# A change to a kernel

A Trainium2 kernel in raw Bass. Each change is traced through the code before it is run; then its result is given, and at the end why.

## The inputs

The reference program's inputs, by name, type and shape:

~~~text
L0_attn_u: float32 [8, 512, 128]
L0_attn_dt: float32 [64]
L0_attn_A: float32 [64]
L0_attn_Bmat: float32 [128, 64]
L0_attn_C: float32 [64, 128]
L0_attn_D: float32 [128]
L0_attn_norm_w: float32 [128]
L0_ffn_w_red: float32 [128, 16]
L0_ffn_wg: float32 [8, 16]
L0_ffn_W1: float32 [8, 128, 256]
L0_ffn_b1: float32 [8, 256]
L0_ffn_W2: float32 [8, 256, 128]
L0_ffn_b2: float32 [8, 128]
L0_c: float32 [8, 128]
L0_wmod: float32 [128, 768]
L1_attn_Wq: float32 [1024, 128]
L1_attn_Wk: float32 [1024, 128]
L1_attn_Wv: float32 [1024, 128]
L1_attn_Wlr: float32 [32, 128]
L1_attn_Wbeta: float32 [32, 128]
L1_attn_Wo: float32 [128, 1024]
L1_attn_W_in_init: float32 [1, 64, 16, 64]
L1_attn_W_out_init: float32 [1, 64, 16, 64]
L1_ffn_Wg: float32 [128, 8]
L1_ffn_W1: float32 [8, 128, 512]
L1_ffn_b1: float32 [8, 512]
L1_ffn_W2: float32 [8, 512, 128]
L1_ffn_b2: float32 [8, 128]
L1_c: float32 [8, 128]
L1_wmod: float32 [128, 768]
~~~

## The kernel

This version passes the check below. Parts that the changes do not touch are left out, as marked.

~~~python
from contextlib import ExitStack
import concourse.bass as bass
from concourse import mybir
ALU = mybir.AluOpType
ACT = mybir.ActivationFunctionType
AX_X = mybir.AxisListType.X
F32 = mybir.dt.float32
BF16 = mybir.dt.bfloat16
I32 = mybir.dt.int32
ds = bass.ds
P = 128
B, L, C = 8, 512, 128
BP = B // 2
CH = 64
NC = L // CH
T = BP * NC
W8 = NC * C
S = 64
G = 16
E = 8
F0 = 256
F1 = 512
CAP = 256
H, D = 16, 64
HP = H // 2
HD = H * D
TILES0 = T + E
GRP = 4
SLOTS1 = E * CAP
LN_EPS, RMS_EPS = 1e-5, 1e-6
BASE_LR, BASE_WD = 0.001, 0.9
SA, CA, GA, SB, CB, GB = range(6)
class Chain:
    def __init__(self, eng, sem):
        self.eng, self.sem, self.base, self.k = eng, sem, 0, 0
    def link(self, ins):
        ins.then_inc(self.sem, 1)
        self.k += 1
        self.eng.wait_ge(self.sem, self.base + self.k)
    def enter(self, i, per):
        self.outer, self.per = self.base + self.k, per
        self.base, self.k = self.outer + i * per, 0
    def leave(self, n):
        assert self.k == self.per, (self.k, self.per)
        self.base, self.k = self.outer + n * self.per, 0
def program(nc, A):
    ctx = ExitStack()
    with ctx:
        def sb(name, shape, dt=F32):
            return ctx.enter_context(nc.sbuf_tensor(name, shape, dt))
        def sem(name):
            return ctx.enter_context(nc.semaphore(name))
# ... lines 53 to 57 left out
        hT = sb("hT", [P, (T + 1) * P])
        w_qkv = sb("w_qkv", [P, 3 * HD])
        w_o = sb("w_o", [P, HP * C])
        w_init = sb("w_init", [P, 3 * HP * P])
        small = sb("small", [P, 512])
        masks = sb("masks", [P, 4 * P], BF16)
        before, before_own, all_ones, own_ones = (masks[:, n * P:(n + 1) * P] for n in range(4))
# ... lines 65 to 68 left out
        arena = sb("arena", [P, 27648])
        def view(at, n, dt=F32):
            v = arena[:, at:at + n]
            return v if dt is F32 else v.bitcast(dt)
# ... lines 73 to 76 left out
        ps = [ctx.enter_context(nc.psum_tensor(f"ps{i}", [P, 1024], F32)) for i in range(4)]
# ... lines 78 to 138 left out
        h_dram = [nc.dram_tensor(f"h_rows{f}", (B * L, C), F32, kind="Internal").ap() for f in range(2)]
        o_dram = nc.dram_tensor("o_rows", (TILES0 * P, C), F32, kind="Internal").ap()
        y_dram = nc.dram_tensor("y_rows", (P + 2 * B * L, C), F32, kind="Internal").ap()
# ... lines 142 to 147 left out
        vT = view(2048, 1024)
        k_tok, v_tok = view(3072, 1024), view(4096, 1024)
        zs = view(5120, 2048)
        prob = view(7168, 2048)
        p_tok, pa, g_tok = view(9216, 1024), view(10240, 1024), view(11264, 1024)
        oT = view(12288, 1024)
        th = [view(13312 + 1024 * u, 1024) for u in range(2)]
        w_dec = view(15360, 4096)
        w_in, w_out, w_outT = view(19456, 2048), view(21504, 2048), view(23552, 2048)
        wd = view(25600, 1024)
        lr = view(26624, 1024)
# ... lines 159 to 171 left out
        a1_w, sel_made, wlb_in = sem("a1_w"), sem("sel_made"), sem("wlb_in")
        rt_mm, rt_tanh, rt_sum, rt_spread, rt_wd, rt_lr, rt_cred = (sem("rt_" + n) for n in ("mm", "tanh", "sum", "spread", "wd", "lr", "cred"))
        pe_z, pe_a, pe_vt, pe_kt, pe_pv, pe_pq, pe_pk, pe_pt, pe_o, pe_gout, pe_y, pe_gin, pe_wt = (
            sem("pe_" + n) for n in ("z", "a", "vt", "kt", "pv", "pq", "pk", "pt", "o", "gout", "y", "gin", "wt"))
        win_set, wout_set = sem("win_set"), sem("wout_set")
        z_centered, z_summed, pk_norm, silu_done, g_done, wout_new, y_scaled, win_new = (
            sem(n) for n in ("z_centered", "z_summed", "pk_norm", "silu_done", "g_done", "wout_new", "y_scaled", "win_new"))
        z_exp, vT_out, tanh_out, vtok_out, ktok_out, ptok_out, oT_out, woutT_out = (
            sem(n) for n in ("z_exp", "vT_out", "tanh_out", "vtok_out", "ktok_out", "ptok_out", "oT_out", "woutT_out"))
        pq_norm, v_scaled, k_scaled, dec_done, x_added = (sem(n) for n in ("pq_norm", "v_scaled", "k_scaled", "dec_done", "x_added"))
# ... lines 182 to 197 left out
        def tiles(ap, i, n=NC):
            return ap[:, ds(i * (n * C), n * C)].rearrange("p (t c) -> p t c", c=C)
        def mod_of(l, bp, j):
            return mod[l][:, ds(bp * (6 * C) + j * C, C)]
        def over_tiles(ap, n=NC):
            return ap.unsqueeze(1).to_broadcast([P, n, C])
        def finish(eng, n):
            eng.drain().then_inc(phase_end, 1)
            eng.wait_ge(phase_end, 5 * n)
        def apart(eng):
            eng.sem_inc(passed, 1)
        @block.sync
        def _(sp):
# ... lines 211 to 219 left out
            for be in range(2):
                half = slice(be * S, be * S + S)
                sp.dma_start(dt2[half], col(A["L0_attn_dt"])).then_inc(a0_in, 16)
                sp.dma_start(a2[half], col(A["L0_attn_A"])).then_inc(a0_in, 16)
                sp.dma_start(cmat[half], A["L0_attn_C"]).then_inc(a0_in, 16)
            sp.dma_start(bmat, A["L0_attn_Bmat"]).then_inc(a0_in, 16)
            sp.dma_start(normw, col(A["L0_attn_norm_w"])).then_inc(a0_in, 16)
            sp.dma_start(d_bc, row(A["L0_attn_D"]).to_broadcast([P, C])).then_inc(a0_in, 16)
            for n, w in enumerate(("Wq", "Wk", "Wv")):
                sp.dma_start(w_qkv[:, n * HD:(n + 1) * HD], A[f"L1_attn_{w}T"]).then_inc(a1_w, 16)
            sp.dma_start(w_o[:, :].rearrange("r (p c) -> r p c", c=C),
                         A["L1_attn_WoT"].rearrange("(p r) c -> r p c", r=P)).then_inc(a1_w, 16)
            sp.wait_ge(consts_made, 1)
            w3 = w_init[:, :].rearrange("r (k p c) -> r k p c", k=3, c=P)
            for k, n in enumerate(("W_inT", "W_out", "W_outT")):
                for h in range(2):
                    half = slice(h * D, h * D + D)
                    sp.dma_start(w3[half, k, :, half], A[n].rearrange("(p h) r c -> h r p c", h=2)[h]).then_inc(a1_w, 16)
            finish(sp, 1)
            finish(sp, 2)
            def store_h(f, k):
                with sp.Fori(0, 2) as i:
                    for u in range(2):
                        bp = i * 2 + u
                        sp.wait_ge(h_ready, bp + (4 * k + 1))
                        sp.dma_start(h_dram[f][ds(bp * (NC * P), NC * P), :].rearrange("(t p) c -> p t c", p=P),
                                     h_st[u].rearrange("p (t c) -> p t c", c=C)).then_inc(h_stored[u], 16)
            sp.dma_start(w1a.rearrange("c (e f) -> c e f", e=E), A["L0_ffn_W1"].rearrange("e c f -> c e f")).then_inc(f0_w, 16)
            sp.dma_start(w2a.rearrange("r (e j c) -> r e j c", e=E, j=2),
                         A["L0_ffn_W2"].rearrange("e (j r) c -> r e j c", r=P)).then_inc(f0_w, 16)
            sp.dma_start(b1a, A["L0_ffn_b1"].rearrange("(a e) f -> a (e f)", a=1).to_broadcast([P, E * F0])).then_inc(f0_w, 16)
            sp.dma_start(b2a, A["L0_ffn_b2"].rearrange("(a e) f -> a (e f)", a=1).to_broadcast([P, E * C])).then_inc(f0_w, 16)
            sp.dma_start(wg_s[0:E, :], A["L0_ffn_wg"]).then_inc(gw, 16)
            sp.dma_start(wred_t[0:16, :], A["L0_ffn_w_redT"]).then_inc(gw, 16)
# ... lines 254 to 270 left out
            for n in range(2 * BP):
                r0 = P + n * NC * P
                sp.dma_start(y_dram[r0:r0 + NC * P, :].rearrange("(t p) c -> p t c", p=P),
                             hT[:, T * P:(T + 1) * P].unsqueeze(1).to_broadcast([P, NC, C])).then_inc(y_zeroed, 16)
            finish(sp, 9)
            sp.dma_start(wg1, A["L1_ffn_Wg"]).then_inc(gw, 16)
            sp.dma_start(b1t, A["L1_b1_cols"]).then_inc(f1_b, 16)
            sp.dma_start(b2b, A["L1_ffn_b2"].rearrange("(a e) f -> a (e f)", a=1).to_broadcast([P, E * C])).then_inc(f1_b, 16)
            def expert_weights(e, u):
                sp.dma_start(w1s[u], A["L1_ffn_W1"].rearrange("e c f -> (e c) f")[ds(e * C, C), :]).then_inc(f1_w[u], 16)
                sp.dma_start(w2s[u].rearrange("r (j c) -> r j c", j=4),
                             A["L1_ffn_W2"].rearrange("e f c -> (e f) c")[ds(e * F1, F1), :].rearrange("(j r) c -> r j c", r=P)
                             ).then_inc(f1_w[u], 16)
# ... lines 284 to 307 left out
        def _(pool):
# ... lines 309 to 340 left out
            def add_shift(l, k, j, f=None):
                with pool.Fori(0, 2) as i:
                    for u in range(2):
                        bp = i * 2 + u
                        pool.wait_ge(ln_scaled, bp + (4 * k + 1))
                        pool.wait_ge(h_turned, bp + (4 * k + 1))
                        if f is not None:
                            pool.wait_ge(h_stored[u], i * 16 + (32 * f + 16))
                        pool.tensor_tensor(h_st[u].rearrange("p (t c) -> p t c", c=C), tiles(xc, bp),
                                           over_tiles(mod_of(l, bp, j)), ALU.add).then_inc(h_ready, 1)
                        yield bp
# ... lines 352 to 360 left out
            finish(pool, 2)
            def gather_back(base):
                with pool.Fori(0, 2) as i:
                    for u in range(2):
                        bp = i * 2 + u
                        pool.wait_ge(back_used, bp + 1)
                        for t in range(NC):
                            pool.tensor_copy(idx_st[8 * u + t], slot_i[:, ds(bp * NC + t, 1)]).then_inc(pool_step2, 1)
                        pool.wait_ge(pool_step2, bp * NC + (base + NC))
                        apart(pool)
                        for t in range(NC):
# ... lines 372 to 400 left out
            pool.affine_select(out=sel[0:64, :].rearrange("k (i p h m) -> k i p h m", i=2, p=HP, h=2),
                               in_=sel[0:64, :].rearrange("k (i p h m) -> k i p h m", i=2, p=HP, h=2),
                               compare_op=ALU.not_equal, fill=1.0, base=-2 * H,
                               pattern=[[-H, 2], [-2, HP], [-1, 2], [0, D]], channel_multiplier=1).then_inc(sel_made, 1)
            for bp in add_shift(1, 2, SA):
                pass
            finish(pool, 7)
            finish(pool, 8)
            pool.sem_inc(x_added, 1)
            with pool.Fori(0, BP) as bp:
                with pool.Fori(0, NC) as c:
                    t = bp * NC + c
                    pool.wait_ge(win_set, bp * 2 + 2)
                    pool.wait_ge(wout_set, bp * 4 + 4)
                    for be in range(2):
                        pool.wait_ge(win_new, t * 2 + (be + 1))
                        pool.wait_ge(wout_new, t * 2 + (be + 1))
                        for k, w in enumerate((w_in, w_out)):
                            last = pool.tensor_tensor(
                                w_dec[:, (2 * k + be) * 1024:(2 * k + be + 1) * 1024].rearrange("r (p c) -> r p c", c=P),
                                w[:, be * 1024:(be + 1) * 1024].rearrange("r (p c) -> r p c", c=P),
                                wd[:, ds(t * 32 + (16 * be + 8 * k), HP)].unsqueeze(2).to_broadcast([P, HP, P]), ALU.mult)
                        last.then_inc(dec_done, 1)
                    pool.wait_ge(z_summed, t * 2 + 2)
                    z4 = zs.rearrange("r (e p k n) -> r e p k n", e=2, p=HP, k=2)
                    r4 = z_rec.rearrange("r (e p k) -> r e p k", e=2, p=HP)
                    pool.tensor_tensor(prob[:, 0:1024].rearrange("r (p e n) -> r e p n", e=2, n=CH), z4[:, :, :, 0, :],
                                       r4[:, :, :, 0].unsqueeze(3).to_broadcast([P, 2, HP, CH]), ALU.mult).then_inc(pq_norm, 1)
                    for buf, at, ready, done in ((v_tok, H, vtok_out, v_scaled), (k_tok, 0, ktok_out, k_scaled)):
                        pool.wait_ge(ready, t + 1)
                        b3 = buf.rearrange("r (h d) -> r h d", d=D)
                        pool.tensor_tensor(b3, b3, lr[:, ds(t * 32 + at, H)].unsqueeze(2).to_broadcast([P, H, D]),
                                           ALU.mult).then_inc(done, 1)
                    pool.wait_ge(y_scaled, t + 1)
                    pool.tensor_tensor(x_sb[:, ds(t * C, C)], x_sb[:, ds(t * C, C)], y_gated, ALU.add).then_inc(x_added, 1)
            finish(pool, 9)
            for bp in add_shift(1, 3, SB, f=1):
                pass
            finish(pool, 10)
# ... lines 440 to 442 left out
            def fetch_rows(e, u):
                pool.wait_ge(x_turned, e + (TILES0 // GRP + 1))
                for t in range(2):
                    pool.tensor_copy(idx_st[2 * u + t], ids_i[:, ds(e + E * t, 1)]).then_inc(pool_step2, 1)
                pool.wait_ge(pool_step2, e * 2 + (n0 + 2))
                apart(pool)
                for t in range(2):
                    pool.indirect_dma_start(gx1[u][:, t * C:(t + 1) * C], None, h_dram[1][:, :],
                                            bass.IndirectOffsetOnAxis(ap=idx_st[2 * u + t], axis=0),
                                            bounds_check=B * L - 1, oob_is_err=False).then_inc(gathered[u], 16)
# ... lines 453 to 489 left out
        def _(act):
# ... lines 491 to 503 left out
            def squares_and_std(k):
                with act.Fori(0, BP) as i:
                    act.wait_ge(ln_centered, i + (4 * k + 1))
                    act.activation(tiles(sq, i), tiles(xc, i), ACT.Square).then_inc(ln_squared, 1)
                act.wait_ge(ln_var, 4 * (k + 1))
                act.activation(rstd, var, ACT.Sqrt, bias=ln_eps, scale=1.0 / C).then_inc(ln_std, 1)
# ... lines 510 to 524 left out
            def out_of_turn(k):
                with act.Fori(0, 2) as i:
                    for u in range(2):
                        bp = i * 2 + u
                        act.wait_ge(h_turned, bp + (4 * k + 3))
                        act.activation(hT_st[u], ps[u][:, :], ACT.Copy).then_inc(hT_ready, 1)
            act.wait_ge(gw, 33)
            act.activation(wg_n[0:E, 0:1], wg_t[0:E, 0:1], ACT.Sqrt).then_inc(gw, 1)
# ... lines 533 to 544 left out
            with act.Fori(0, 2) as i:
                for u in range(2):
                    bp = i * 2 + u
                    act.wait_ge(h_turned, bp + (2 * BP + 3))
                    act.activation(hT[:, ds(bp * W8, W8)], ps[u][:, :], ACT.Copy).then_inc(hT_ready, 1)
            finish(act, 7)
            with act.Fori(0, 4) as i:
# ... lines 552 to 557 left out
            act.wait_ge(pe_pv, 1)
            act.activation(vT, ps[0][:, :], ACT.Copy).then_inc(vT_out, 1)
            act.wait_ge(pe_pq, 1)
            act.activation(th[0], ps[1][:, :], ACT.Tanh, scale=0.5).then_inc(tanh_out, 1)
            act.wait_ge(pe_pk, 1)
            act.activation(th[1], ps[2][:, :], ACT.Tanh, scale=0.5).then_inc(tanh_out, 1)
            with act.Fori(0, BP) as bp:
                act.wait_ge(woutT_out, bp * (2 * NC) + 2)
                for be in range(2):
                    for k, w in ((1, w_out), (2, w_outT)):
                        act.activation(w[:, be * 1024:(be + 1) * 1024], w_init[:, k * 1024:(k + 1) * 1024],
                                       ACT.Copy).then_inc(wout_set, 1)
                with act.Fori(0, NC) as c:
                    t = bp * NC + c
                    for be in range(2):
                        z = zs[:, be * 1024:(be + 1) * 1024]
                        act.wait_ge(z_centered, t * 2 + (be + 1))
                        act.activation(z, z, ACT.Exp, scale=0.5).then_inc(z_exp, 1)
                    act.wait_ge(pe_vt, t + 1)
                    act.activation(v_tok, ps[3][:, :], ACT.Copy).then_inc(vtok_out, 1)
                    act.wait_ge(pe_pv, t + 2)
                    act.activation(vT, ps[0][:, :], ACT.Copy).then_inc(vT_out, 1)
                    act.wait_ge(pe_kt, t + 1)
                    act.activation(k_tok, ps[3][:, :], ACT.Copy).then_inc(ktok_out, 1)
                    act.wait_ge(pe_pq, t + 2)
                    act.activation(th[0], ps[1][:, :], ACT.Tanh, scale=0.5).then_inc(tanh_out, 1)
                    act.wait_ge(pe_pk, t + 2)
                    act.activation(th[1], ps[0][:, :], ACT.Tanh, scale=0.5).then_inc(tanh_out, 1)
                    act.wait_ge(pe_pt, t + 1)
                    act.activation(p_tok, ps[3][:, :], ACT.Copy).then_inc(ptok_out, 1)
                    act.wait_ge(pe_o, t + 1)
                    act.activation(oT, ps[1][:, :], ACT.Copy).then_inc(oT_out, 1)
                    for be, bank in ((0, 0), (1, 3)):
                        act.wait_ge(pe_wt, t * 2 + (be + 1))
                        act.activation(w_outT[:, be * 1024:(be + 1) * 1024], ps[bank][:, :], ACT.Copy).then_inc(woutT_out, 1)
            finish(act, 9)
            squares_and_std(3)
            out_of_turn(3)
# ... lines 596 to 600 left out
            with act.Fori(0, E // 2) as i:
                for u in range(2):
                    e = i * 2 + u
                    act.wait_ge(h_mm, e + (TILES0 + 1))
                    for j in range(4):
                        last = act.activation(hg1[u][:, j * 256:(j + 1) * 256], ps[1 + u][:, j * 256:(j + 1) * 256],
                                              ACT.Gelu_apprx_tanh, bias=b1t[:, ds(e * 4 + j, 1)])
                    last.then_inc(hg_ready, 1)
            finish(act, 11)
            finish(act, 12)
        @block.vector
        def _(dve):
# ... lines 613 to 677 left out
            def logits_out(k, dst):
                with dve.Fori(0, 2) as i:
                    for u in range(2):
                        bp = i * 2 + u
                        dve.wait_ge(lg_mm, bp + (4 * k + 1))
                        dve.tensor_copy(dst[:, ds(bp * (NC * E), NC * E)], ps[2][:, u * 512:u * 512 + NC * E]).then_inc(lg_out, 1)
# ... lines 684 to 750 left out
            def add_bias1(g):
                of = [dve.value_load(t_exp_i[0:1, ds(g * GRP + t, 1)], min_val=0, max_val=E - 1) for t in range(GRP)]
                for t, e in enumerate(of):
                    dve.wait_ge(h_mm, g * GRP + (t // 2 * 2 + 2))
                    dve.tensor_tensor(hb[:, t * F0:(t + 1) * F0], ps[1][:, t * F0:(t + 1) * F0], b1a[:, ds(e * F0, F0)],
                                      ALU.add).then_inc(hb_ready, 1)
            def turned_out(g):
                dve.wait_ge(hg_turned, g + 1)
                dve.tensor_copy(hgT, ps[2][:, :]).then_inc(hgT_ready, 1)
            def add_bias2(g, u, n):
                of = [dve.value_load(t_exp_i[0:1, ds(g * GRP + t, 1)], min_val=0, max_val=E - 1) for t in range(GRP)]
                dve.wait_ge(o_stored[u], n * 16 + 16)
                dve.wait_ge(o_mm, g * GRP + GRP)
                for t, e in enumerate(of):
                    dve.tensor_tensor(o_st[u][:, t * C:(t + 1) * C], ps[3][:, t * C:(t + 1) * C], b2a[:, ds(e * C, C)],
                                      ALU.add).then_inc(o_ready, 1)
            def rows_out(g):
                dve.wait_ge(x_turned, g + 3)
                dve.tensor_copy(xg, ps[0][:, 0:GRP * C]).then_inc(xg_ready, 1)
# ... lines 770 to 807 left out
            dve.tensor_copy(rate_spread[0:32, :].rearrange("r (g n) -> r g n", n=CH),
                            rate_sums[0:32, :].unsqueeze(2).to_broadcast([32, 64, CH])).then_inc(rt_spread, 1)
            dve.wait_ge(rt_wd, 1)
            for k in range(2):
# ... lines 812 to 825 left out
            with dve.Fori(0, BP) as bp:
                dve.wait_ge(win_new, bp * (2 * NC) + 2)
                for be in range(2):
                    dve.tensor_copy(w_in[:, be * 1024:(be + 1) * 1024], w_init[:, 0:1024]).then_inc(win_set, 1)
                with dve.Fori(0, NC) as c:
                    t = bp * NC + c
# ... lines 832 to 849 left out
                    dve.tensor_tensor(prob[:, 1024:2048].rearrange("r (p e n) -> r e p n", e=2, n=CH), z4[:, :, :, 1, :],
                                      r4[:, :, :, 1].unsqueeze(3).to_broadcast([P, 2, HP, CH]), ALU.mult).then_inc(pk_norm, 1)
                    for j, bank in ((0, 1), (1, 0)):
                        dve.wait_ge(tanh_out, t * 2 + (j + 3))
                        dve.scalar_tensor_tensor(qk[:, j * 1024:(j + 1) * 1024], th[j], 1.0, ps[bank][:, :],
                                                 ALU.add, ALU.mult).then_inc(silu_done, 1)
                    h3 = lambda ap: ap.rearrange("r (h d) -> r h d", d=D)
                    dve.wait_ge(pe_a, t + 1)
                    dve.wait_ge(ptok_out, t + 1)
                    chain.link(dve.tensor_tensor(pa, p_tok, ps[2][:, :], ALU.mult))
                    chain.link(dve.tensor_reduce(s_sum, h3(pa), AX_X, ALU.add))
                    dve.tensor_tensor(h3(pa), h3(ps[2][:, :]), s_sum.unsqueeze(2).to_broadcast([P, H, D]), ALU.subtract
                                      ).then_inc(dve_step2, 1)
                    dve.wait_ge(dve_step2, t + 1)
                    dve.tensor_tensor(g_tok, pa, p_tok, ALU.mult).then_inc(g_done, 1)
                    def update(w, k, be, bank, done):
                        for h in range(2):
                            half = slice(h * D, h * D + D)
                            last = dve.tensor_tensor(
                                w[half, be * 1024:(be + 1) * 1024].rearrange("r (p c) -> r p c", c=P)[:, :, half],
                                w_dec[half, (2 * k + be) * 1024:(2 * k + be + 1) * 1024].rearrange("r (p c) -> r p c", c=P)[:, :, half],
                                ps[bank][half, :].rearrange("r (p c) -> r p c", c=P)[:, :, half], ALU.add)
                        last.then_inc(done, 1)
                    for be, bank in ((0, 0), (1, 3)):
                        dve.wait_ge(dec_done, t * 2 + (be + 1))
                        dve.wait_ge(pe_gout, t * 2 + (be + 1))
                        update(w_out, 1, be, bank, wout_new)
                    dve.wait_ge(pe_y, t + 1)
                    dve.wait_ge(x_added, t + 1)
                    dve.tensor_tensor(y_gated, ps[1][:, 0:C], mod_of(1, bp, GA), ALU.mult).then_inc(y_scaled, 1)
                    for be, bank in ((0, 2), (1, 1)):
                        dve.wait_ge(pe_gin, t * 2 + (be + 1))
                        update(w_in, 0, be, bank, win_new)
            chain.base = chain.outer + T * chain.per
            chain.k = 0
            finish(dve, 9)
# ... lines 886 to 960 left out
            def slot_rows_out(e):
                dve.wait_ge(x_turned, e + (TILES0 // GRP + 3))
                dve.tensor_copy(xg1, ps[0][:, 0:2 * C]).then_inc(xg_ready, 1)
            def results_out(e, u):
                dve.wait_ge(o1_free, e + 1)
                dve.wait_ge(o_mm, e + (TILES0 + 1))
                dve.tensor_tensor(o1_st[u].rearrange("p (t c) -> p t c", c=C),
                                  ps[3][:, u * 512:u * 512 + 2 * C].rearrange("p (t c) -> p t c", c=C),
                                  over_tiles(b2b[:, ds(e * C, C)], 2), ALU.add).then_inc(o_ready, 1)
# ... lines 970 to 991 left out
        def _(pe):
# ... lines 993 to 1006 left out
            def turn(u, bp, k, last_use):
                pe.wait_ge(h_ready, bp + (4 * k + 1))
                for t in range(NC):
                    mm = pe.transpose(ps[u][:, t * P:(t + 1) * P], h_st[u][:, t * C:(t + 1) * C], ident[:, :])
                mm.then_inc(h_turned, 1)
# ... lines 1012 to 1032 left out
            def turn_and_gate(k, f, w):
                with pe.Fori(0, 2) as i:
                    for u in range(2):
                        bp = i * 2 + u
                        turn(u, bp, k, None)
                        pe.wait_ge(hT_ready, bp + (4 * k + 1))
                        pe.wait_ge(lg_out, bp + (4 * f + 1))
                        for t in range(NC):
                            mm = pe.matmul(ps[2][:, u * 512 + t * E:u * 512 + (t + 1) * E], hT_st[u][:, t * P:(t + 1) * P], w,
                                           start=True, stop=True)
                        mm.then_inc(lg_mm, 1)
# ... lines 1044 to 1065 left out
            def turn_x(g, u, n):
                pe.wait_ge(gathered[u], n * (16 * GRP) + 16 * GRP)
                for t in range(GRP):
                    mm = pe.transpose(ps[0][:, t * P:(t + 1) * P], gx[u][:, t * C:(t + 1) * C], ident[:, :])
                mm.then_inc(x_turned, 1)
            def first_product(g):
                of = [pe.value_load(t_exp_i[0:1, ds(g * GRP + t, 1)], min_val=0, max_val=E - 1) for t in range(GRP)]
                pe.wait_ge(xg_ready, g + 1)
                for t, e in enumerate(of):
                    pe.matmul(ps[1][:, t * F0:(t + 1) * F0], xg[:, t * P:(t + 1) * P], w1a[:, ds(e * F0, F0)],
                              start=True, stop=True).then_inc(h_mm, 1)
            def turn_hidden(g):
                pe.wait_ge(hg_ready, g + 1)
                for t in range(2 * GRP):
                    mm = pe.transpose(ps[2][:, t * P:(t + 1) * P], hb[:, t * P:(t + 1) * P], ident[:, :])
                mm.then_inc(hg_turned, 1)
            def second_product(g):
                of = [pe.value_load(t_exp_i[0:1, ds(g * GRP + t, 1)], min_val=0, max_val=E - 1) for t in range(GRP)]
                pe.wait_ge(hgT_ready, g + 1)
                for t, e in enumerate(of):
                    for j in range(2):
                        mm = pe.matmul(ps[3][:, t * C:(t + 1) * C], hgT[:, (2 * t + j) * P:(2 * t + j + 1) * P],
                                       w2a[:, ds(e * F0 + j * C, C)], start=(j == 0), stop=(j == 1))
                    mm.then_inc(o_mm, 1)
# ... lines 1090 to 1114 left out
            with pe.Fori(0, 4) as i:
                for u in range(2):
                    n = i * 2 + u
                    pe.wait_ge(rt_sum, n + 1)
                    pe.matmul(ps[u][0:64, 0:512], w_lb, hT[:, ds(n * 512, 512)], start=True, stop=True).then_inc(rt_mm, 1)
            pe.wait_ge(rt_sum, 10)
            for n in range(2 * HP):
# ... lines 1122 to 1128 left out
            mm.then_inc(rt_lr, 1)
            pe.sem_inc(win_new, 2)
            pe.sem_inc(wout_new, 2)
            pe.sem_inc(woutT_out, 2)
            finish(pe, 8)
            def project(j, bank, at, done):
                for p in range(HP):
                    mm = pe.matmul(ps[bank][:, p * P:(p + 1) * P], w_qkv[:, j * HD + p * P:j * HD + (p + 1) * P],
                                   hT[:, ds(at, P)], start=True, stop=True)
                mm.then_inc(done, 1)
            def turn_pairs(src, bank, done):
                for p in range(HP):
                    mm = pe.transpose(ps[bank][:, p * P:(p + 1) * P], src(p), ident[:, :])
                mm.then_inc(done, 1)
            def gradient(left, right, be, bank, done):
                half = slice(be * CH, be * CH + CH)
                for p in range(HP):
                    c = slice(p * P, (p + 1) * P)
                    mm = pe.matmul(ps[bank][:, c], left[half, c], right[half, c], start=True, stop=True)
                mm.then_inc(done, 1)
            pe.wait_ge(a1_w, 16 * 10)
            project(2, 0, 0, pe_pv)
            project(0, 1, 0, pe_pq)
            project(1, 2, 0, pe_pk)
            pe.wait_ge(vT_out, 1)
            with pe.Fori(0, BP) as bp:
                with pe.Fori(0, NC) as c:
                    t = bp * NC + c
                    pe.wait_ge(win_set, bp * 2 + 2)
                    pe.wait_ge(wout_set, bp * 4 + 4)
                    w4 = lambda w, be, p: w[:, be * 1024 + p * P:be * 1024 + (p + 1) * P]
                    pe.wait_ge(silu_done, t * 2 + 2)
                    for be in range(2):
                        pe.wait_ge(win_new, t * 2 + (be + 1))
                        pe.wait_ge(woutT_out, t * 2 + 1)
                        for p in range(HP):
                            mm = pe.matmul(ps[be][:, p * P:(p + 1) * P].rearrange("r (k n) -> r k n", k=2), w4(w_in, be, p),
                                           qk.rearrange("r (k p e n) -> r k p e n", k=2, p=HP, e=2)[:, :, p, be, :],
                                           start=True, stop=True)
                        mm.then_inc(pe_z, 1)
                    pe.wait_ge(woutT_out, t * 2 + 2)
                    pe.wait_ge(vT_out, t + 1)
                    for p in range(HP):
                        for be in range(2):
                            mm = pe.matmul(ps[2][be * CH:(be + 1) * CH, p * P:(p + 1) * P],
                                           vT[:, p * P + be * CH:p * P + (be + 1) * CH], w4(w_outT, be, p),
                                           start=True, stop=True)
                    mm.then_inc(pe_a, 1)
                    turn_pairs(lambda p: vT[:, p * P:(p + 1) * P], 3, pe_vt)
                    pe.wait_ge(z_centered, t * 2 + 1)
                    project(2, 0, t * P + P, pe_pv)
                    pe.wait_ge(vtok_out, t + 1)
                    turn_pairs(lambda p: qk[:, 1024 + p * P:1024 + (p + 1) * P], 3, pe_kt)
                    pe.wait_ge(z_centered, t * 2 + 2)
                    project(0, 1, t * P + P, pe_pq)
                    pe.wait_ge(vT_out, t + 2)
                    project(1, 0, t * P + P, pe_pk)
                    pe.wait_ge(ktok_out, t + 1)
                    pe.wait_ge(pk_norm, t + 1)
                    turn_pairs(lambda p: prob[:, 1024 + p * P:1024 + (p + 1) * P], 3, pe_pt)
# ... lines 1189 to 1195 left out
                    pe.wait_ge(silu_done, t * 2 + 4)
                    pe.wait_ge(ptok_out, t + 1)
                    pe.wait_ge(v_scaled, t + 1)
                    for be, bank in ((0, 0), (1, 3)):
                        gradient(p_tok, v_tok, be, bank, pe_gout)
                    pe.wait_ge(oT_out, t + 1)
                    for p in range(HP):
                        mm = pe.matmul(ps[1][:, 0:C], oT[:, p * P:(p + 1) * P], w_o[:, p * C:(p + 1) * C],
                                       start=(p == 0), stop=(p == HP - 1))
                    mm.then_inc(pe_y, 1)
                    pe.wait_ge(g_done, t + 1)
                    pe.wait_ge(k_scaled, t + 1)
                    gradient(k_tok, g_tok, 0, 2, pe_gin)
                    pe.wait_ge(y_scaled, t + 1)
                    gradient(k_tok, g_tok, 1, 1, pe_gin)
                    for be, bank in ((0, 0), (1, 3)):
                        pe.wait_ge(wout_new, t * 2 + (be + 3))
                        turn_pairs(lambda p: w4(w_out, be, p), bank, pe_wt)
            finish(pe, 9)
            pe.wait_ge(gw, 55)
            turn_and_gate(3, 1, wg1)
# ... lines 1217 to 1220 left out
            pe.wait_ge(lg_out, 10)
            pe.matmul(ps[2][:, 0:512], all_ones, ohb1, start=True, stop=True).then_inc(cnt_done, 1)
            pe.wait_ge(rhs_ready, 4)
            def slot_numbers(t, u, first, last):
                pe.wait_ge(hot_made, t + (T // 8 + 1))
                for k in range(2):
                    for j in range(2):
                        mm = pe.matmul(ps[0][:, j * 512:j * 512 + 16], pos_hot[u][:, k * CAP + j * P:k * CAP + (j + 1) * P],
                                       rhs1[:, ds((t + k * T) * 16, 16)], start=first and k == 0, stop=last and k == 1)
                mm.then_inc(hot_used, 1)
                return mm
# ... lines 1232 to 1242 left out
            def turn_slots(e, u, n):
                pe.wait_ge(gathered[u], n * 32 + (16 * TILES0 // 2 + 32))
                for t in range(2):
                    mm = pe.transpose(ps[0][:, t * P:(t + 1) * P], gx1[u][:, t * C:(t + 1) * C], ident[:, :])
                mm.then_inc(x_turned, 1)
            def slots_first(e, u, n):
                pe.wait_ge(f1_w[u], n * 32 + 32)
                pe.wait_ge(xg_ready, e + (g0 + 1))
                for j in range(4):
                    mm = pe.matmul(ps[1 + u][:, j * 256:(j + 1) * 256], w1s[u][:, j * P:(j + 1) * P], xg1, start=True, stop=True)
                mm.then_inc(h_mm, 1)
            def slots_second(e, u):
                pe.wait_ge(hg_ready, e + (g0 + 1))
                for t in range(2):
                    for j in range(4):
                        mm = pe.matmul(ps[3][:, u * 512 + t * C:u * 512 + (t + 1) * C],
                                       hg1[u][:, j * 256 + t * P:j * 256 + (t + 1) * P],
                                       w2s[u][:, j * C:(j + 1) * C], start=(j == 0), stop=(j == 3))
                mm.then_inc(o_mm, 1)
# ... lines 1262 to 1274 left out
INS = ["L0_attn_u", "L0_attn_dt", "L0_attn_A", "L0_attn_Bmat", "L0_attn_C", "L0_attn_D", "L0_attn_norm_w",
       "L0_ffn_wg", "L0_ffn_W1", "L0_ffn_b1", "L0_ffn_W2", "L0_ffn_b2", "L0_wmod",
       "L1_ffn_Wg", "L1_ffn_W1", "L1_ffn_b1", "L1_ffn_W2", "L1_ffn_b2", "L1_wmod"]
def layouts(inputs):
# ... lines 1279 to 1284 left out
    w_in, w_out = np.asarray(inputs["L1_attn_W_in_init"])[0], np.asarray(inputs["L1_attn_W_out_init"])[0]
    a["L0_ffn_w_redT"] = t(inputs["L0_ffn_w_red"], 1, 0)
    a["L1_b1_cols"] = t(np.asarray(inputs["L1_ffn_b1"]).reshape(E, F1 // P, P), 2, 0, 1).reshape(P, -1)
    a["W_inT"] = t(w_in, 1, 2, 0)
    a["W_out"] = t(w_out, 1, 0, 2)
    a["W_outT"] = t(w_out, 1, 2, 0)
    return a
def kernel(**inputs):
    import numpy as np
    import concourse.bacc as bacc
    from concourse.bass_utils import run_bass_kernel_spmd
    nc = bacc.Bacc("TRN2", target_bir_lowering=False, num_devices=1)
    arrays = layouts(inputs)
    A = {n: nc.dram_tensor(f"in_{n}", a.shape, mybir.dt.from_np(a.dtype), kind="ExternalInput").ap()
         for n, a in arrays.items()}
    A["out"] = nc.dram_tensor("out_x", (B, L, C), F32, kind="ExternalOutput").ap()
    program(nc, A)
    r = run_bass_kernel_spmd(nc, [{f"in_{n}": a for n, a in arrays.items()}], core_ids=[0])
    return r.results[0]["out_x"]
~~~

## The check

Each version is built for the chip and then run in the instruction-level simulator with its race detector on. The run must end, and the outputs must be finite and agree with the reference within bounds. A version can fail by a data race, a semaphore race, a deadlock, NaN or inf, wrong values, a read of memory that it has not written, or a refusal by the build. The simulator fills memory that was never written with NaN and refuses most reads of bytes that still belong to an earlier tile.

## Change 1, to the kernel above

~~~diff
--- before.py
+++ after.py
@@ -58,7 +58,7 @@
         hT = sb("hT", [P, (T + 1) * P])
         w_qkv = sb("w_qkv", [P, 3 * HD])
         w_o = sb("w_o", [P, HP * C])
-        w_init = sb("w_init", [P, 3 * HP * P])
+        w_init = sb("w_init", [P, 2 * HP * P])
         small = sb("small", [P, 512])
         masks = sb("masks", [P, 4 * P], BF16)
         before, before_own, all_ones, own_ones = (masks[:, n * P:(n + 1) * P] for n in range(4))
@@ -149,7 +149,8 @@
         k_tok, v_tok = view(3072, 1024), view(4096, 1024)
         zs = view(5120, 2048)
         prob = view(7168, 2048)
-        p_tok, pa, g_tok = view(9216, 1024), view(10240, 1024), view(11264, 1024)
+        p_tok, pa = view(9216, 1024), v_tok
+        g_pad, v_pad = view(10240, 2048), sb("v_pad", [P, 2048])[:, :]
         oT = view(12288, 1024)
         th = [view(13312 + 1024 * u, 1024) for u in range(2)]
         w_dec = view(15360, 4096)
@@ -230,8 +231,8 @@
             sp.dma_start(w_o[:, :].rearrange("r (p c) -> r p c", c=C),
                          A["L1_attn_WoT"].rearrange("(p r) c -> r p c", r=P)).then_inc(a1_w, 16)
             sp.wait_ge(consts_made, 1)
-            w3 = w_init[:, :].rearrange("r (k p c) -> r k p c", k=3, c=P)
-            for k, n in enumerate(("W_inT", "W_out", "W_outT")):
+            w3 = w_init[:, :].rearrange("r (k p c) -> r k p c", k=2, c=P)
+            for k, n in enumerate(("W_inT", "W_out")):
                 for h in range(2):
                     half = slice(h * D, h * D + D)
                     sp.dma_start(w3[half, k, :, half], A[n].rearrange("(p h) r c -> h r p c", h=2)[h]).then_inc(a1_w, 16)
@@ -405,13 +406,15 @@
             for bp in add_shift(1, 2, SA):
                 pass
             finish(pool, 7)
+            pool.memset(g_pad, 0.0)
+            pool.memset(v_pad, 0.0)
             finish(pool, 8)
             pool.sem_inc(x_added, 1)
             with pool.Fori(0, BP) as bp:
                 with pool.Fori(0, NC) as c:
                     t = bp * NC + c
                     pool.wait_ge(win_set, bp * 2 + 2)
-                    pool.wait_ge(wout_set, bp * 4 + 4)
+                    pool.wait_ge(wout_set, bp * 2 + 2)
                     for be in range(2):
                         pool.wait_ge(win_new, t * 2 + (be + 1))
                         pool.wait_ge(wout_new, t * 2 + (be + 1))
@@ -426,13 +429,25 @@
                     r4 = z_rec.rearrange("r (e p k) -> r e p k", e=2, p=HP)
                     pool.tensor_tensor(prob[:, 0:1024].rearrange("r (p e n) -> r e p n", e=2, n=CH), z4[:, :, :, 0, :],
                                        r4[:, :, :, 0].unsqueeze(3).to_broadcast([P, 2, HP, CH]), ALU.mult).then_inc(pq_norm, 1)
-                    for buf, at, ready, done in ((v_tok, H, vtok_out, v_scaled), (k_tok, 0, ktok_out, k_scaled)):
-                        pool.wait_ge(ready, t + 1)
-                        b3 = buf.rearrange("r (h d) -> r h d", d=D)
-                        pool.tensor_tensor(b3, b3, lr[:, ds(t * 32 + at, H)].unsqueeze(2).to_broadcast([P, H, D]),
-                                           ALU.mult).then_inc(done, 1)
+                    pool.wait_ge(vtok_out, t + 1)
+                    chain.enter(t, 1)
+                    for be in range(2):
+                        half = slice(be * CH, be * CH + CH)
+                        last = pool.tensor_tensor(v_pad[half, :].rearrange("r (h e d) -> r h e d", e=2, d=D)[:, :, be, :],
+                                                  v_tok[half, :].rearrange("r (h d) -> r h d", d=D),
+                                                  lr[half, ds(t * 32 + H, H)].unsqueeze(2).to_broadcast([CH, H, D]), ALU.mult)
+                        if be == 0:
+                            chain.link(last)
+                    last.then_inc(v_scaled, 1)
+                    pool.wait_ge(v_scaled, t + 1)
+                    chain.base, chain.k = chain.outer, 0
+                    pool.wait_ge(ktok_out, t + 1)
+                    b3 = k_tok.rearrange("r (h d) -> r h d", d=D)
+                    pool.tensor_tensor(b3, b3, lr[:, ds(t * 32, H)].unsqueeze(2).to_broadcast([P, H, D]),
+                                       ALU.mult).then_inc(k_scaled, 1)
                     pool.wait_ge(y_scaled, t + 1)
                     pool.tensor_tensor(x_sb[:, ds(t * C, C)], x_sb[:, ds(t * C, C)], y_gated, ALU.add).then_inc(x_added, 1)
+            chain.base = chain.outer + T
             finish(pool, 9)
             for bp in add_shift(1, 3, SB, f=1):
                 pass
@@ -562,19 +577,22 @@
             act.wait_ge(pe_pk, 1)
             act.activation(th[1], ps[2][:, :], ACT.Tanh, scale=0.5).then_inc(tanh_out, 1)
             with act.Fori(0, BP) as bp:
-                act.wait_ge(woutT_out, bp * (2 * NC) + 2)
+                act.wait_ge(wout_new, bp * (2 * NC) + 2)
                 for be in range(2):
-                    for k, w in ((1, w_out), (2, w_outT)):
-                        act.activation(w[:, be * 1024:(be + 1) * 1024], w_init[:, k * 1024:(k + 1) * 1024],
-                                       ACT.Copy).then_inc(wout_set, 1)
+                    act.activation(w_out[:, be * 1024:(be + 1) * 1024], w_init[:, 1024:2048], ACT.Copy).then_inc(wout_set, 1)
                 with act.Fori(0, NC) as c:
                     t = bp * NC + c
-                    for be in range(2):
+                    for be, bank in ((0, 3), (1, 2)):
+                        act.wait_ge(pe_wt, t * 2 + (be + 1))
+                        act.activation(w_outT[:, be * 1024:(be + 1) * 1024], ps[bank][:, :], ACT.Copy).then_inc(woutT_out, 1)
+                    def exponentials(be):
                         z = zs[:, be * 1024:(be + 1) * 1024]
                         act.wait_ge(z_centered, t * 2 + (be + 1))
                         act.activation(z, z, ACT.Exp, scale=0.5).then_inc(z_exp, 1)
+                    exponentials(0)
                     act.wait_ge(pe_vt, t + 1)
                     act.activation(v_tok, ps[3][:, :], ACT.Copy).then_inc(vtok_out, 1)
+                    exponentials(1)
                     act.wait_ge(pe_pv, t + 2)
                     act.activation(vT, ps[0][:, :], ACT.Copy).then_inc(vT_out, 1)
                     act.wait_ge(pe_kt, t + 1)
@@ -587,9 +605,6 @@
                     act.activation(p_tok, ps[3][:, :], ACT.Copy).then_inc(ptok_out, 1)
                     act.wait_ge(pe_o, t + 1)
                     act.activation(oT, ps[1][:, :], ACT.Copy).then_inc(oT_out, 1)
-                    for be, bank in ((0, 0), (1, 3)):
-                        act.wait_ge(pe_wt, t * 2 + (be + 1))
-                        act.activation(w_outT[:, be * 1024:(be + 1) * 1024], ps[bank][:, :], ACT.Copy).then_inc(woutT_out, 1)
             finish(act, 9)
             squares_and_std(3)
             out_of_turn(3)
@@ -856,30 +871,35 @@
                     h3 = lambda ap: ap.rearrange("r (h d) -> r h d", d=D)
                     dve.wait_ge(pe_a, t + 1)
                     dve.wait_ge(ptok_out, t + 1)
+                    dve.wait_ge(v_scaled, t + 1)
                     chain.link(dve.tensor_tensor(pa, p_tok, ps[2][:, :], ALU.mult))
                     chain.link(dve.tensor_reduce(s_sum, h3(pa), AX_X, ALU.add))
                     dve.tensor_tensor(h3(pa), h3(ps[2][:, :]), s_sum.unsqueeze(2).to_broadcast([P, H, D]), ALU.subtract
                                       ).then_inc(dve_step2, 1)
                     dve.wait_ge(dve_step2, t + 1)
-                    dve.tensor_tensor(g_tok, pa, p_tok, ALU.mult).then_inc(g_done, 1)
+                    for be in range(2):
+                        half = slice(be * CH, be * CH + CH)
+                        last = dve.tensor_tensor(g_pad[half, :].rearrange("r (h e d) -> r h e d", e=2, d=D)[:, :, be, :],
+                                                 h3(pa[half, :]), h3(p_tok[half, :]), ALU.mult)
+                    last.then_inc(g_done, 1)
                     def update(w, k, be, bank, done):
                         for h in range(2):
                             half = slice(h * D, h * D + D)
                             last = dve.tensor_tensor(
                                 w[half, be * 1024:(be + 1) * 1024].rearrange("r (p c) -> r p c", c=P)[:, :, half],
                                 w_dec[half, (2 * k + be) * 1024:(2 * k + be + 1) * 1024].rearrange("r (p c) -> r p c", c=P)[:, :, half],
-                                ps[bank][half, :].rearrange("r (p c) -> r p c", c=P)[:, :, half], ALU.add)
+                                ps[bank][half, :].rearrange("r (p e c) -> r p e c", e=2, c=D)[:, :, be, :], ALU.add)
                         last.then_inc(done, 1)
-                    for be, bank in ((0, 0), (1, 3)):
+                    dve.wait_ge(pe_gout, t + 1)
+                    for be in range(2):
                         dve.wait_ge(dec_done, t * 2 + (be + 1))
-                        dve.wait_ge(pe_gout, t * 2 + (be + 1))
-                        update(w_out, 1, be, bank, wout_new)
+                        update(w_out, 1, be, 0, wout_new)
                     dve.wait_ge(pe_y, t + 1)
                     dve.wait_ge(x_added, t + 1)
                     dve.tensor_tensor(y_gated, ps[1][:, 0:C], mod_of(1, bp, GA), ALU.mult).then_inc(y_scaled, 1)
-                    for be, bank in ((0, 2), (1, 1)):
-                        dve.wait_ge(pe_gin, t * 2 + (be + 1))
-                        update(w_in, 0, be, bank, win_new)
+                    dve.wait_ge(pe_gin, t + 1)
+                    for be in range(2):
+                        update(w_in, 0, be, 2, win_new)
             chain.base = chain.outer + T * chain.per
             chain.k = 0
             finish(dve, 9)
@@ -1129,7 +1149,6 @@
             mm.then_inc(rt_lr, 1)
             pe.sem_inc(win_new, 2)
             pe.sem_inc(wout_new, 2)
-            pe.sem_inc(woutT_out, 2)
             finish(pe, 8)
             def project(j, bank, at, done):
                 for p in range(HP):
@@ -1140,13 +1159,12 @@
                 for p in range(HP):
                     mm = pe.transpose(ps[bank][:, p * P:(p + 1) * P], src(p), ident[:, :])
                 mm.then_inc(done, 1)
-            def gradient(left, right, be, bank, done):
-                half = slice(be * CH, be * CH + CH)
-                for p in range(HP):
-                    c = slice(p * P, (p + 1) * P)
-                    mm = pe.matmul(ps[bank][:, c], left[half, c], right[half, c], start=True, stop=True)
+            def gradient(left, right, bank, done):
+                for h in range(H):
+                    mm = pe.matmul(ps[bank][h % 2 * D:(h % 2 + 1) * D, h // 2 * P:(h // 2 + 1) * P],
+                                   left[:, h * D:(h + 1) * D], right[:, h * P:(h + 1) * P], start=True, stop=True)
                 mm.then_inc(done, 1)
-            pe.wait_ge(a1_w, 16 * 10)
+            pe.wait_ge(a1_w, 16 * 8)
             project(2, 0, 0, pe_pv)
             project(0, 1, 0, pe_pq)
             project(1, 2, 0, pe_pk)
@@ -1155,26 +1173,29 @@
                 with pe.Fori(0, NC) as c:
                     t = bp * NC + c
                     pe.wait_ge(win_set, bp * 2 + 2)
-                    pe.wait_ge(wout_set, bp * 4 + 4)
                     w4 = lambda w, be, p: w[:, be * 1024 + p * P:be * 1024 + (p + 1) * P]
                     pe.wait_ge(silu_done, t * 2 + 2)
                     for be in range(2):
                         pe.wait_ge(win_new, t * 2 + (be + 1))
-                        pe.wait_ge(woutT_out, t * 2 + 1)
                         for p in range(HP):
                             mm = pe.matmul(ps[be][:, p * P:(p + 1) * P].rearrange("r (k n) -> r k n", k=2), w4(w_in, be, p),
                                            qk.rearrange("r (k p e n) -> r k p e n", k=2, p=HP, e=2)[:, :, p, be, :],
                                            start=True, stop=True)
                         mm.then_inc(pe_z, 1)
+                    pe.wait_ge(wout_set, bp * 2 + 2)
+                    for be, bank in ((0, 3), (1, 2)):
+                        pe.wait_ge(wout_new, t * 2 + (be + 1))
+                        turn_pairs(lambda p: w4(w_out, be, p), bank, pe_wt)
+                    pe.wait_ge(woutT_out, t * 2 + 1)
+                    pe.wait_ge(vT_out, t + 1)
+                    turn_pairs(lambda p: vT[:, p * P:(p + 1) * P], 3, pe_vt)
                     pe.wait_ge(woutT_out, t * 2 + 2)
-                    pe.wait_ge(vT_out, t + 1)
                     for p in range(HP):
                         for be in range(2):
                             mm = pe.matmul(ps[2][be * CH:(be + 1) * CH, p * P:(p + 1) * P],
                                            vT[:, p * P + be * CH:p * P + (be + 1) * CH], w4(w_outT, be, p),
                                            start=True, stop=True)
                     mm.then_inc(pe_a, 1)
-                    turn_pairs(lambda p: vT[:, p * P:(p + 1) * P], 3, pe_vt)
                     pe.wait_ge(z_centered, t * 2 + 1)
                     project(2, 0, t * P + P, pe_pv)
                     pe.wait_ge(vtok_out, t + 1)
@@ -1196,8 +1217,7 @@
                     pe.wait_ge(silu_done, t * 2 + 4)
                     pe.wait_ge(ptok_out, t + 1)
                     pe.wait_ge(v_scaled, t + 1)
-                    for be, bank in ((0, 0), (1, 3)):
-                        gradient(p_tok, v_tok, be, bank, pe_gout)
+                    gradient(p_tok, v_pad, 0, pe_gout)
                     pe.wait_ge(oT_out, t + 1)
                     for p in range(HP):
                         mm = pe.matmul(ps[1][:, 0:C], oT[:, p * P:(p + 1) * P], w_o[:, p * C:(p + 1) * C],
@@ -1205,12 +1225,7 @@
                     mm.then_inc(pe_y, 1)
                     pe.wait_ge(g_done, t + 1)
                     pe.wait_ge(k_scaled, t + 1)
-                    gradient(k_tok, g_tok, 0, 2, pe_gin)
-                    pe.wait_ge(y_scaled, t + 1)
-                    gradient(k_tok, g_tok, 1, 1, pe_gin)
-                    for be, bank in ((0, 0), (1, 3)):
-                        pe.wait_ge(wout_new, t * 2 + (be + 3))
-                        turn_pairs(lambda p: w4(w_out, be, p), bank, pe_wt)
+                    gradient(k_tok, g_pad, 2, pe_gin)
             finish(pe, 9)
             pe.wait_ge(gw, 55)
             turn_and_gate(3, 1, wg1)
@@ -1287,7 +1302,6 @@
     a["L1_b1_cols"] = t(np.asarray(inputs["L1_ffn_b1"]).reshape(E, F1 // P, P), 2, 0, 1).reshape(P, -1)
     a["W_inT"] = t(w_in, 1, 2, 0)
     a["W_out"] = t(w_out, 1, 0, 2)
-    a["W_outT"] = t(w_out, 1, 2, 0)
     return a
 def kernel(**inputs):
     import numpy as np
~~~

### Trace

1. The hunks in order.
- `w_init` goes from 3072 to 2048 fp32 columns.
- `pa` becomes `v_tok` (arena 4096..5119); `g_pad` covers arena 10240..12287; `v_pad` is a new 2048-column tensor.
- SP loads only `W_inT` and `W_out`.
- Pool adds two memsets between `finish(pool, 7)` and `finish(pool, 8)`, waits `wout_set` at `bp*2+2`, and writes `v_pad` in halves with `chain` and `v_scaled`.
- ACT sets only `w_out`, copies ps3/ps2 to `w_outT` at the start of a chunk, and puts exponential 1 behind `v_tok`.
- DVE waits `v_scaled`, writes `g_pad` by halves, and reads gradients from ps0 and ps2 for both `be`.
- PE drops the `woutT_out` seed, has a new `gradient`, waits `a1_w` at 128, and turns `w_out` at the chunk start into ps3/ps2.
- `layouts` drops `W_outT`.

2. Space. `w_init` gives back 4096 B per partition and `v_pad` takes 8192, a net of +4096 B. The total cannot be formed, since lines 53-57, 65-68 and 73-76 are left out. `g_pad` is exactly the old `pa` plus `g_tok`.

3. Load counts. Three `w_qkv` loads, one `w_o` and 2*2 for `w_init` make 8, so `a1_w` ends at 128 and PE's `16 * 8` is exact. ACT reads `w_init[:, 1024:2048]`; is that after the DMA? ACT first passes `act.wait_ge(pe_pv, 1)`, whose producer follows PE's wait on 128. The DVE read is unchanged at 0:1024, but its preceding lines 812 to 825 are left out. The off-diagonal fill of `w_init` is also left out.

4. Gradient arithmetic. Head h=3: lhsT is `left[:, 192:256]`, K=128 and 64 columns; rhs is `right[:, 384:512]`, 128 columns. The output is partitions 64..127, columns 128..255. In `v_pad[half].rearrange("r (h e d)...")[:, :, be, :]`, tokens of `be=0` hold only e=0 columns and tokens of `be=1` only e=1; the rest must be zero. So output columns e=0 sum only `be=0` tokens and e=1 only `be=1`. `update` reads `ps[bank][half].rearrange("r (p e c)...")[:, :, be, :]`, which is 64 x 8 x 64, matching `w[...][:, :, half]`. Heads end at h=15: columns 896..1023. Each matmul has `start=True` and stays inside one 2 KiB bank (512 columns), and nothing accumulates across them, so cleared bits do no harm.

5. The zeros. `pool.memset(v_pad, 0.0)` touches fresh memory, and `finish(pool, 8)` drains before phase 9. `pool.memset(g_pad, 0.0)` touches arena 10240..12287 during phase 8. Could a phase 8 buffer (`sel`, `rate_spread`) lie there? Those views sit in lines 142 to 147, left out; this stays unresolved and is carried to the end. In phase 9 the printed views leave that span to `g_pad` alone (`p_tok` ends at 10239, `oT` begins at 12288).

6. Pool chain. At t=0, `enter(0, 1)` gives base=outer, `link` waits outer+1; at t=17 it waits outer+18; at t=31, outer+32. The reset `chain.base, chain.k = chain.outer, 0` keeps the next trace-time base right, and afterwards base=outer+32 equals the increments made. The definition of `chain` in the Pool block is not printed. The link matters: the Trainium skill's GPSIMD Engine Reference says consecutive Pool instructions do not synchronise the cores, and with it the first half is completed before the second is issued; `v_scaled` at t+1 covers both.

7. `pa` on `v_tok`. The reader is Pool, the writer then DVE: `dve.wait_ge(v_scaled, t + 1)` orders them. Next, ACT overwrites `v_tok` at t+1 after `pe_vt` >= t+2. PE issued that turn after `pe.wait_ge(g_done, t + 1)`, and `g_done` comes from the last reader of `pa`. PE itself no longer reads `v_tok`.

8. `v_pad` and `g_pad` reuse. Pool passes `y_scaled` >= t+1 in chunk t; it follows `pe_y`, which follows gout on PE, where matmuls complete in program order. So gout has finished before Pool writes `v_pad` in chunk t+1. DVE passes `pe_gin` >= t+1 before rewriting `g_pad`.

9. PSUM, chunk t in PE order.
- z0 to ps0: its last reader was `update(w_out...)` in chunk t-1, before `win_new` t*2+1 on DVE.
- z1 to ps1: its last reader, `y_gated`, also precedes that.
- `w_out` turns to ps3: the previous ACT reader gave `ptok_out`, waited before gout. To ps2: DVE's `w_in` updates ended by `win_new` t*2+2. At t=0 ps2 holds the first k projection, read before `silu_done` 2.
- `vT` turn into ps3 after `woutT_out` t*2+1; `pe_a` into ps2 after t*2+2; both are ACT's copies out.
- gout to ps0 after `silu_done` t*2+4, covering tanh and the DVE read of ps0.
- gin to ps2 after `g_done`, which follows both DVE reads of `pe_a`'s result.
The removed `y_scaled` wait on PE protected ps1 from gin, and gin now goes to ps2. The `pe_o` lines are left out, but ACT reads that result from ps1 and PE waits `oT_out` before y.

10. Counts. `woutT_out` has no seed and rises by 2 a chunk: 1,2 at t=0; 17,18 at t=8; 63,64 at t=31, as waited. `wout_new` is seeded to 2, then 2 a chunk: at t=8 PE needs 17 and 18, and has 18; ACT at bp=1 needs 18. `wout_set` is 2 per bp, ending at 8, matching `bp*2+2`. `pe_gout` and `pe_gin` are one each, matching t+1.

11. Overwrite of `w_out` at bp=1. Its readers in chunk 7 are the turn (ACT waited `pe_wt` 16), `pe_o` (waited 8), and Pool's decay, which `dec_done` places before DVE's update. DVE's update itself is covered by `wout_new` 18.
   `w_outT` is rewritten at t+1 after ACT passed `pe_pv`, later than `pe_a` on PE.

12. Deadlock question: ACT now starts with `pe_wt`, PE needs `wout_set`. ACT gives `wout_set` and DVE gives `win_set` before their inner loops, and PE's turns otherwise need only `silu_done`, `win_new` and `wout_new` from the previous chunk. Exponential 1 waits behind `pe_vt`, and PE issues that turn before any `z_centered` wait. DVE's new `v_scaled` needs Pool's `z_summed` and `vtok_out`, both earlier on their engines. Pool does not need `g_done` before it. No ring forms.

13. Operand rules. DVE's halves `pa[half]` and `p_tok[half]` start at one partition, 0 or 64, so no cross-quadrant pair arises. Pool touches no PSUM. An output at partition 64 with 64 columns is a proper column tile. fp32 transposes into fp32 PSUM are as before.

14. Weighing. No printed line gives a fault. The riskiest new access is `pa` over `v_tok`, closed by `dve.wait_ge(v_scaled, t + 1)` and `pe.wait_ge(g_done, t + 1)`. What remains is unseen: the phase 8 occupant of 10240..12287 and the 4 KiB of growth. The forecast is that the version passes; if not, a race or damage through the `g_pad` memset would be the likeliest cause.

Verdict before the run: it passes the check (chance of passing: 82 in 100).

### Result

The version passed the check.

## Why change 1 passed

A near version failed with a data race:

~~~text
RaceCondition: Serialization hazard (Pool instruction with Q7 core 0 reading SBUF partitions 64-79 then Pool instruction with Q7 core 4 reading SBUF partitions 64-79): the earlier instruction is Pool instruction #203 and engine Pool is only synchronized with Pool instructions through #195 when the current instruction issues; two Q7 cores both reading, or both writing, the same 16 SBUF partitions at the same time can corrupt data and hang the Pool engine (seen on trn2 hardware). Make the Pool engine wait for the earlier instruction's completion before it issues the current one.
Earlier instruction:
[cut]
~~~

From that version to this one (the hunks that bear on the fault; one other is left out):

~~~diff
--- before.py
+++ after.py
@@ -151,8 +151,8 @@
         prob = view(7168, 2048)
         p_tok, pa = view(9216, 1024), v_tok
-        g_pad, v_pad = view(10240, 2048), view(17408, 2048)
+        g_pad, v_pad = view(10240, 2048), sb("v_pad", [P, 2048])[:, :]
         oT = view(12288, 1024)
         th = [view(13312 + 1024 * u, 1024) for u in range(2)]
-        w_dec = view(15360, 2048)
+        w_dec = view(15360, 4096)
         w_in, w_out, w_outT = view(19456, 2048), view(21504, 2048), view(23552, 2048)
         wd = view(25600, 1024)
@@ -420,10 +420,8 @@
                         pool.wait_ge(wout_new, t * 2 + (be + 1))
                         for k, w in enumerate((w_in, w_out)):
-                            for h in range(2):
-                                half = slice(h * D, h * D + D)
-                                last = pool.tensor_tensor(
-                                    w_dec[half, (2 * k + be) * 512:(2 * k + be + 1) * 512].rearrange("r (p c) -> r p c", c=D),
-                                    w[half, be * 1024:(be + 1) * 1024].rearrange("r (p c) -> r p c", c=P)[:, :, half],
-                                    wd[half, ds(t * 32 + (16 * be + 8 * k), HP)].unsqueeze(2).to_broadcast([D, HP, D]), ALU.mult)
+                            last = pool.tensor_tensor(
+                                w_dec[:, (2 * k + be) * 1024:(2 * k + be + 1) * 1024].rearrange("r (p c) -> r p c", c=P),
+                                w[:, be * 1024:(be + 1) * 1024].rearrange("r (p c) -> r p c", c=P),
+                                wd[:, ds(t * 32 + (16 * be + 8 * k), HP)].unsqueeze(2).to_broadcast([P, HP, P]), ALU.mult)
                         last.then_inc(dec_done, 1)
                     pool.wait_ge(z_summed, t * 2 + 2)
@@ -433,4 +431,5 @@
                                        r4[:, :, :, 0].unsqueeze(3).to_broadcast([P, 2, HP, CH]), ALU.mult).then_inc(pq_norm, 1)
                     pool.wait_ge(vtok_out, t + 1)
+                    chain.enter(t, 1)
                     for be in range(2):
                         half = slice(be * CH, be * CH + CH)
@@ -438,5 +437,9 @@
                                                   v_tok[half, :].rearrange("r (h d) -> r h d", d=D),
                                                   lr[half, ds(t * 32 + H, H)].unsqueeze(2).to_broadcast([CH, H, D]), ALU.mult)
+                        if be == 0:
+                            chain.link(last)
                     last.then_inc(v_scaled, 1)
+                    pool.wait_ge(v_scaled, t + 1)
+                    chain.base, chain.k = chain.outer, 0
                     pool.wait_ge(ktok_out, t + 1)
                     b3 = k_tok.rearrange("r (h d) -> r h d", d=D)
@@ -445,4 +448,5 @@
                     pool.wait_ge(y_scaled, t + 1)
                     pool.tensor_tensor(x_sb[:, ds(t * C, C)], x_sb[:, ds(t * C, C)], y_gated, ALU.add).then_inc(x_added, 1)
+            chain.base = chain.outer + T
             finish(pool, 9)
             for bp in add_shift(1, 3, SB, f=1):
~~~

The riskiest place is the new pair of half-height Pool multiplies into `v_pad`. Pool's cores are counted from the operand's start partition. The half at partition 64 therefore has core 0 on partitions 64-79, while a full-height Pool instruction has core 4 there. Two cores both reading, or both writing, the same 16 partitions need a completion wait between the instructions; this rule comes from the message.

Around the `v_pad` halves the passing version has these waits. `chain.link(last)` holds the partition-64 half until the first half is complete. `pool.wait_ge(v_scaled, t + 1)` holds the full-height `k_tok` multiply until the partition-64 half is complete. The decay product is full height again, so it never shifts the cores.

The near version had neither wait and also cut the decay into halves at partitions 0 and 64. Its message names core 0, then core 4, both reading partitions 64-79. That is a partition-64 instruction followed by a full-height one starting at 0, since a 64-partition half at 0 never reaches partitions 64-79. The printed part does not name the lines. The likely pair is a decay half at 64 before the full-height `prob` product.

The remaining reuse also holds: `dve.wait_ge(v_scaled, t + 1)` orders `pa` over `v_tok`.

On a chip. No chip run of this version is shown, and a pass in the simulator leaves that open.

The trace in hindsight. The forecast was right. Step 6 came nearest to deciding it. It recounted the chain correctly (18 at t=17, 32 at t=31) and said the first half completes before the second is issued. Its ground, that consecutive Pool instructions do not synchronise the cores, is only part of the matter: it never asked which core serves partition 64 onward in each instruction. It also passed over `pool.wait_ge(v_scaled, t + 1)` before the `k_tok` multiply, which closes the other edge.

Steps 2, 3, 5, 6 and 9 rested in part on left-out lines. The pass settles, for the simulator, the space, the phase 8 occupant of 10240..12287, the Pool `chain`, the fill of `w_init` and the `pe_o` order.

To carry over. When a Pool instruction is split into partition halves, count the Q7 cores from each operand's start partition, and check for a completion wait both before and after each instruction whose start differs from its neighbour's.
